# A change to a kernel

A Trainium2 kernel in Tile for eight cores. Each change is traced through the code before it is run; then its result is given, and at the end why.

## The inputs

From the reference program:

~~~python
kernel_name = 'mk_seq_preln_d1_jaxref_r4_5b733f'
~~~

The reference program's inputs, by name, type and shape, before any split over the cores:

~~~text
L0_attn_x: bfloat16 [1, 4096, 256]
L0_attn_w_qkv: bfloat16 [256, 768]
L0_attn_w_out: bfloat16 [256, 256]
L0_ffn_Wg: bfloat16 [8, 256, 256]
L0_ffn_Wu: bfloat16 [8, 256, 256]
L0_ffn_Wd: bfloat16 [8, 256, 256]
L0_ffn_Wr: bfloat16 [256, 8]
L0_ffn_temperature: bfloat16 [1]
~~~

## The kernel

This version passes the check below.

~~~python
import math
import numpy as np
import ml_dtypes
from concourse import bass, mybir
from concourse.libnrt import PhysicalAddress, get_fabric, logical_to_physical_core_id
A = mybir.AluOpType
F = mybir.ActivationFunctionType
X = mybir.AxisListType.X
BF = mybir.dt.bfloat16
F32 = mybir.dt.float32
POOL = mybir.EngineType.Pool
SP = mybir.EngineType.SP
NCORE = 8
TOK = 512
NT = 4
D = 256
H = 16
HD = 16
NE = 8
LOWER = 0.5 - math.log(4.0 / 3.0)
UPPER = 0.5
CENTER = 1.0 / math.e
M = HD + 1
def input_shard_spec():
    return {"L0_attn_x": (None, ("core_a", "core_b", "hbm"), None)}
def _tables():
    half = HD // 2
    inv = (1.0 / 10000.0 ** (np.arange(half, dtype=np.float32) / half)).astype(np.float32)
    fr = np.arange(NCORE * TOK, dtype=np.float32)[:, None] * inv[None, :]
    scale = float(HD ** (-0.25))
    cos = np.cos(fr) * scale
    sin = np.sin(fr) * scale
    cs = np.concatenate([cos, cos, -sin, sin], axis=1)
    cs = cs.reshape(NCORE, NT, 128, 32).transpose(0, 2, 1, 3).reshape(NCORE, 128, NT * 32)
    sel = np.zeros((NCORE, 128, NCORE), np.float32)
    for r in range(NCORE):
        sel[r, :, :r] = 1.0
    percore = np.concatenate([cs, sel], axis=2).astype(ml_dtypes.bfloat16)
    p = np.arange(128)
    ident = np.eye(128)
    caus = (p[:, None] <= p[None, :]) * 1.0
    block = (p[:, None] // HD == np.arange(8 * M)[None, :] // M) * 1.0
    neg = np.where(p[:, None] > p[None, :], -1e30, 0.0)
    cst = np.concatenate([ident, caus, neg, block], axis=1).astype(ml_dtypes.bfloat16)
    par = np.stack([(p // 16) % 2 == 0, (p // 16) % 2 == 1], axis=1)
    tri = np.broadcast_to((np.arange(8)[None, :] < np.arange(8)[:, None]).reshape(1, 64), (128, 64))
    f32c = np.concatenate([par, tri], axis=1).astype(np.float32)
    return percore, cst, f32c
def _zip(*gens):
    gens = [[g, n] for g, n in gens]
    while gens:
        for item in list(gens):
            for _ in range(item[1]):
                try:
                    next(item[0])
                except StopIteration:
                    gens.remove(item)
                    break
def _run(g):
    for _ in g:
        pass
def kernel(tc, ins, outs):
    nc = tc.nc
    V, S, P, T = nc.vector, nc.scalar, nc.gpsimd, nc.tensor
    x_d, out_d = ins["L0_attn_x"], outs[0]
    percore, cst_np, f32_np = _tables()
    t_pc = nc.inline_tensor(percore, name="t_percore")
    t_cst = nc.inline_tensor(cst_np, name="t_cst")
    t_f32 = nc.inline_tensor(f32_np, name="t_f32")
    wsc = nc.dram_tensor("wsc", [2, NE, 256], BF)
    G8 = [list(range(8))]
    with (
        tc.sbuf_pool(name="sb", bufs=1) as sb,
        tc.sbuf_pool(name="wk", bufs=3) as wk,
        tc.psum_pool(name="mm", bufs=6) as mm,
        tc.psum_pool(name="ac", bufs=2) as ac,
    ):
        xs = sb.tile([128, NT, D], BF, name="xs")
        x_v = x_d[0].rearrange("(c p) d -> p c d", p=128)
        for h in range(2):
            nc.sync.dma_start(out=xs[:, 2 * h : 2 * h + 2], in_=x_v[:, 2 * h : 2 * h + 2])
        cst = sb.tile([128, 3 * 128 + 8 * M], BF, name="cst")
        nc.scalar.dma_start(out=cst[:], in_=t_cst[:, :])
        wqkv = sb.tile([128, 2, 768], BF, name="wqkv")
        nc.scalar.dma_start(out=wqkv[:], in_=ins["L0_attn_w_qkv"].rearrange("(k p) f -> p k f", p=128))
        S.preload_act_table_set("natural_log_exp_and_others")
        pid = nc.scalar.partition_id()
        pc = sb.tile([128, NT * 32 + 8], BF, name="pc")
        nc.scalar.dma_start(out=pc[:], in_=t_pc[bass.ds(pid, 1)].rearrange("o p f -> p (o f)"))
        f32c = sb.tile([128, 66], F32, name="f32c")
        nc.sync.dma_start(out=f32c[:], in_=t_f32[:, :])
        wout = sb.tile([128, 2, D], BF, name="wout")
        nc.sync.dma_start(out=wout[:], in_=ins["L0_attn_w_out"].rearrange("(k p) f -> p k f", p=128))
        wr = sb.tile([128, 2, NE], BF, name="wr")
        nc.sync.dma_start(out=wr[:], in_=ins["L0_ffn_Wr"].rearrange("(k p) f -> p k f", p=128))
        tmp_d = ins["L0_ffn_temperature"]
        temp = sb.tile([128, 1], BF, name="temp")
        nc.sync.dma_start(out=temp[:], in_=tmp_d[:].unsqueeze(0).broadcast_to([128, 1]))
        wg = sb.tile([128, NE, 2, 256], BF, name="wg")
        wu = sb.tile([128, NE, 2, 256], BF, name="wu")
        wd = sb.tile([128, NE, 2, 256], BF, name="wd")
        for t, n, s in ((wg, "L0_ffn_Wg", 0), (wu, "L0_ffn_Wu", 0), (wg, "L0_ffn_Wg", 4), (wu, "L0_ffn_Wu", 4)):
            for e in range(s, s + 4, 2):
                nc.sync.dma_start(out=t[:, e : e + 2], in_=ins[n][e : e + 2].rearrange("e (k p) f -> p e k f", p=128))
        for e in range(0, NE, 2):
            nc.sync.dma_start(
                out=wd[:, e : e + 2], in_=ins["L0_ffn_Wd"][e : e + 2].rearrange("e (k p) f -> p e k f", p=128)
            )
        ident = cst[:, 0:128]
        caus = cst[:, 128:256]
        neg = cst[:, 256:384]
        block = cst[:, 384 : 384 + 8 * M]
        par = f32c[:, 0:2]
        tri = f32c[:, 2:66]
        sel = pc[:, NT * 32 : NT * 32 + 8]
        pcv = pc[:, 0 : NT * 32].rearrange("p (c f) -> p c f", f=32)
        wz = sb.tile([128, 512], BF, name="wz")
        V.memset(wz[:], 0.0)
        def warmup(bank, n):
            for _ in range(n):
                T.matmul(bank, wz[:, 0:128], wz[:], start=True, stop=True, skip_group_check=True)
        vext = sb.tile([128, NT, H, M], BF, name="vext")
        V.memset(vext[:], 1.0)
        mhalf = sb.tile([128, 2], F32, name="mhalf")
        V.memset(mhalf[:], -0.5)
        cb = sb.tile([128, 1], F32, name="cb")
        V.memset(cb[:], 0.5 - CENTER)
        eps = sb.tile([128, 1], F32, name="eps")
        V.memset(eps[:], 1e-5)
        xnT = sb.tile([128, 2, TOK], BF, name="xnT")
        kf = sb.tile([128, NT, 256], BF, name="kf")
        qT = sb.tile([128, 2, TOK], BF, name="qT")
        kTm = sb.tile([128, 2, 2, TOK], BF, name="kTm")
        kvl = sb.tile([128, NT, 2, 8 * M], BF, name="kvl")
        tot = sb.tile([128, 2, 8 * M], F32, name="tot")
        cmp_ = sb.tile([128, 2 * M], BF, name="cmp")
        every = sb.tile([128, 8, 2 * M], BF, name="every")
        kvg = sb.tile([128, 2, 8 * M], BF, name="kvg")
        attnT = sb.tile([128, 2, TOK], BF, name="attnT")
        x2 = sb.tile([128, NT, D], F32, name="x2")
        xn2T = sb.tile([128, 2, TOK], BF, name="xn2T")
        lg = sb.tile([128, NT, NE], F32, name="lg")
        hs = sb.tile([128, NE, 2, TOK], BF, name="hs")
        xo = sb.tile([128, NT, D], BF, name="xo")
        wbc = sb.tile([128, 2, NE, 256], BF, name="wbc")
        gath = sb.tile([128, NT, NCORE, D], BF, name="gath")
        rt_ = sb.tile([128, 1], F32, name="rtmp")
        def hsl(h):
            return slice(h * 256, (h + 1) * 256)
        def csl(c):
            return slice(c * 128, (c + 1) * 128)
        mv1 = sb.tile([128, NT, 2], F32, name="mv1")
        rs1 = sb.tile([128, NT], F32, name="rs1")
        def ln1_stats(c):
            st = wk.tile([128, 6], F32, name="st", bufs=4)
            V.bn_stats(out=st[:], in_=xs[:, c])
            return st
        def ln1_aggr(c, st):
            V.bn_aggr(out=mv1[:, c], in_=st[:])
        def ln1_rstd(h):
            hc = slice(2 * h, 2 * h + 2)
            S.activation(out=rs1[:, hc], in_=mv1[:, hc, 1], func=F.Ln, bias=eps[:])
            S.activation(out=rs1[:, hc], in_=rs1[:, hc], func=F.Exp, scale=-0.5)
        def ln1_norm(c):
            xn = wk.tile([128, D], BF, name="xn", bufs=4)
            V.tensor_scalar(
                out=xn[:], in0=xs[:, c], scalar1=mv1[:, c, 0:1], scalar2=rs1[:, c : c + 1],
                op0=A.subtract, op1=A.mult,
            )
            return xn
        def xt(h, xns):
            tp = mm.tile([128, 2, 2, 128], BF, name="tp", tag="mm")
            for i in range(2):
                for k in range(2):
                    T.transpose(tp[:, k, i], xns[i][:, k * 128 : (k + 1) * 128], ident)
            return tp
        def xt_evac(h, tp, copy):
            copy(out=xnT[:, :, hsl(h)], in_=tp[:].rearrange("p k c t -> p k (c t)"))
        def proj(h, col, name, pool=mm, tag="mm"):
            ps = pool.tile([128, 2, 256], F32, name=name, tag=tag)
            for i in range(2):
                for k in range(2):
                    T.matmul(
                        ps[:, i], xnT[:, k, csl(2 * h + i)], wqkv[:, k, col : col + 256],
                        start=(i == 0 and k == 0), stop=k == 1, skip_group_check=True,
                    )
            return ps
        def raw_evac(ps, nm, split=False):
            raw = wk.tile([128, 2, 256], BF, name="raw" + nm)
            if split:
                S.copy(raw[:, 0], ps[:, 0])
                S.copy(raw[:, 1], ps[:, 1])
            else:
                S.copy(raw[:], ps[:])
            return raw
        def rope_m1(raw, h, nm, eng, split=False):
            m1 = wk.tile([128, 2, 256], BF, name="m1" + nm)
            for cs in ((slice(0, 1), slice(1, 2)) if split else (slice(0, 2),)):
                n = cs.stop - cs.start
                eng.tensor_tensor(
                    out=m1[:, cs].rearrange("p c (h j) -> p c h j", j=16),
                    in0=raw[:, cs].rearrange("p c (h j) -> p c h j", j=16),
                    in1=pcv[:, 2 * h + cs.start : 2 * h + cs.stop, 0:16].unsqueeze(2).broadcast_to([128, n, 16, 16]),
                    op=A.mult,
                )
            return m1
        def rope_m2(raw, h, nm, eng):
            m2 = wk.tile([128, 2, 256], BF, name="m2" + nm)
            for i in range(2):
                eng.tensor_tensor(
                    out=m2[:, i].rearrange("p (h s j) -> p h s j", s=2, j=8),
                    in0=raw[:, i].rearrange("p (h s j) -> p h s j", s=2, j=8)[:, :, ::-1, :],
                    in1=pcv[:, 2 * h + i, 16:32]
                    .rearrange("p (s j) -> p s j", s=2)
                    .unsqueeze(1)
                    .broadcast_to([128, 16, 2, 8]),
                    op=A.mult,
                )
            return m2
        def rope_add(m1, m2, nm):
            xr = wk.tile([128, 2, 256], BF, name="xr" + nm)
            V.tensor_tensor(out=xr[:], in0=m1[:], in1=m2[:], op=A.add)
            return xr
        def rope_exp(xr, nm):
            ex = wk.tile([128, 2, 256], BF, name="ex" + nm)
            S.activation(out=ex[:], in_=xr[:], func=F.Exp)
            return ex
        def elu_p1(xr):
            p1 = wk.tile([128, 2, 256], BF, name="p1", bufs=4)
            V.tensor_scalar(out=p1[:], in0=xr[:], scalar1=1.0, scalar2=None, op0=A.add)
            return p1
        def elu_min(ex):
            V.tensor_scalar(out=ex[:], in0=ex[:], scalar1=1.0, scalar2=None, op0=A.min)
        def elu_max(p1, ex, dst):
            V.tensor_tensor(out=dst, in0=p1[:], in1=ex[:], op=A.max)
        def vevac(ps, h):
            S.copy(vext[:, 2 * h : 2 * h + 2, :, 0:16], ps[:].rearrange("p c (h m) -> p c h m", m=16))
        blk2 = block.unsqueeze(1).broadcast_to([128, 2, 8 * M])
        def state(c, kvs, last):
            for hf in range(2):
                T.matmul(
                    kvs[:, hf], kf[:, c, hf * 128 : (hf + 1) * 128],
                    vext[:, c, hf * 8 : hf * 8 + 8].rearrange("p h m -> p (h m)"),
                    start=(c == 0 and hf == 0), stop=c == last, skip_group_check=True,
                )
        def prefix(c, kvs):
            V.tensor_tensor(out=kvl[:, c], in0=kvs[:], in1=blk2, op=A.mult)
        def compact():
            with nc.allow_low_precision(reason="one non-zero term per sum"):
                V.tensor_reduce(
                    out=cmp_[:].rearrange("p (a m) -> p a m", m=M),
                    in_=tot[:].rearrange("p a (h m) -> p a m h", m=M),
                    axis=X,
                    op=A.add,
                )
        selid = sb.tile([128, NCORE, 128], BF, name="selid")
        def recv_init():
            P.tensor_tensor(
                out=selid[:],
                in0=ident.unsqueeze(1).broadcast_to([128, NCORE, 128]),
                in1=sel.unsqueeze(2).broadcast_to([128, NCORE, 128]),
                op=A.mult,
            )
        def recv_sum(bank):
            for r in range(NCORE):
                T.matmul(
                    bank[:, 0 : 2 * M], selid[:, r], every[:, r],
                    start=r == 0, stop=r == NCORE - 1, skip_group_check=True,
                )
        def recv_expand(bank):
            V.tensor_tensor(
                out=kvg[:].rearrange("p a (h m) -> p a h m", m=M),
                in0=bank[:, 0 : 2 * M].rearrange("p (a m) -> p a m", m=M).unsqueeze(2).broadcast_to([128, 2, 8, M]),
                in1=block.rearrange("p (h m) -> p h m", m=M).unsqueeze(1).broadcast_to([128, 2, 8, M]),
                op=A.mult,
            )
        def q_rope_t(ms, qps, first):
            for k in range(2):
                for i in range(2):
                    T.matmul(
                        qps[:, k, csl(i)], ms[:, i, k * 128 : (k + 1) * 128], ident,
                        start=(first and k == 0 and i == 0), stop=not first, skip_group_check=True,
                    )
        def q_exp(qps):
            ex = wk.tile([128, 2, 256], BF, name="exq")
            S.activation(out=ex[:], in_=qps[:], func=F.Exp)
            return ex
        def q_max(h, qps, ex):
            V.scalar_tensor_tensor(
                out=qT[:, :, hsl(h)], in0=qps[:], scalar=1.0, in1=ex[:], op0=A.add, op1=A.max
            )
        def kt_mask(h, kraw):
            for e in range(2):
                P.tensor_scalar(
                    out=kTm[:, e, :, hsl(h)], in0=kraw[:], scalar1=par[:, e : e + 1], scalar2=None, op0=A.mult
                )
        def tr4(src, h, nm, tp=None):
            if tp is None:
                tp = mm.tile([128, 2, 2, 128], BF, name=nm, tag="mm")
            for k in range(2):
                for i in range(2):
                    T.transpose(tp[:, k, i], src[:, 2 * h + i, k * 128 : (k + 1) * 128], ident)
            return tp[:].rearrange("p k c t -> p k (c t)")
        def kt_evac(h, tp, e):
            S.activation(out=kTm[:, e, :, hsl(h)], in_=tp, func=F.Copy, scale=par[:, e : e + 1])
        def sbank():
            at = wk.tile([128, 4, 4, 128], BF, name="at", bufs=3)
            return at, []
        def sneg(sm, n, neg_too):
            n4 = neg.unsqueeze(1).broadcast_to([128, 4, 128])
            for _ in range(n):
                sp = mm.tile([128, 4, 128], F32, name="sp", tag="mm")
                if neg_too:
                    T.matmul(sp[:], ident, n4, start=True, stop=False, skip_group_check=True)
                sm[1].append(sp)
        def smul(c, sm, nact):
            sps = sm[1]
            for hf in range(2):
                for e in range(2):
                    for j in range(4):
                        pr = slice(32 * j, 32 * j + 32)
                        T.matmul(
                            sps[j][:, hf * 2 + e], kTm[pr, e, hf, csl(c)], qT[pr, hf, csl(c)],
                            start=(j >= nact and hf == 0 and e == 0), stop=(hf == 1 and e == 1), skip_group_check=True,
                        )
        def smat(c, nact):
            sm = sbank()
            sneg(sm, nact, True)
            sneg(sm, 4 - nact, False)
            smul(c, sm, nact)
            return sm
        def vmask(sm, j):
            V.tensor_tensor(
                out=sm[0][:, j], in0=sm[1][j][:], in1=caus.unsqueeze(1).broadcast_to([128, 4, 128]), op=A.mult
            )
        def amask(sm, j):
            S.activation(out=sm[0][:, j], in_=sm[1][j][:], func=F.Relu)
        def avmat(c, at, js, first, last=False):
            for n, j in enumerate(js):
                for hf in range(2):
                    for e in range(2):
                        h = hf * 8 + j * 2 + e
                        T.matmul(
                            avs[c][:, h], at[:, j, hf * 2 + e], vext[:, c, h],
                            start=first, stop=last and n == len(js) - 1 and hf == 1 and e == 1, skip_group_check=True,
                        )
                        first = False
        def inter(c, av, kv, last=False):
            for hf in range(2):
                T.matmul(
                    av[:, hf * 8 : hf * 8 + 8].rearrange("p h m -> p (h m)"), qT[:, hf, csl(c)], kv[:, hf],
                    start=False, stop=last, skip_group_check=True,
                )
        def norm_max(c):
            dn = wk.tile([128, H], F32, name="dn")
            V.tensor_scalar(out=dn[:], in0=avs[c][:, :, 16], scalar1=1e-6, scalar2=None, op0=A.max)
            return dn
        def norm_rec(dn):
            V.reciprocal(out=dn[:], in_=dn[:])
        def norm_mul(c, dn):
            a = wk.tile([128, H, HD], BF, name="attn")
            V.tensor_tensor(
                out=a[:], in0=avs[c][:, :, 0:16], in1=dn[:].unsqueeze(2).broadcast_to([128, H, HD]), op=A.mult
            )
            return a[:].rearrange("p h m -> p (h m)")
        avs = [None] * NT
        def av_all(c, sm):
            avs[c] = ac.tile([128, H, M], F32, name="av", tag="ac")
            avmat(c, sm[0], (0, 3), True)
            inter(c, avs[c], kvl[:, c])
            inter(c, avs[c], kvg)
            avmat(c, sm[0], (1, 2), False, True)
        def att_tr(c, a, pool=ac, tag="ac"):
            tp = pool.tile([128, 2, 128], BF, name="tpa", tag=tag)
            for k in range(2):
                T.transpose(tp[:, k], a[:, k * 128 : (k + 1) * 128], ident)
            return tp
        def att_ev(c, tp):
            S.copy(attnT[:, :, csl(c)], tp[:])
        def att_t(c, a):
            att_ev(c, att_tr(c, a, mm, "mm"))
        def oproj(c, pool=mm, tag="mm"):
            po = pool.tile([128, D], F32, name="po", tag=tag)
            T.matmul(po[:], ident, xs[:, c], start=True, stop=False)
            for hf in range(2):
                T.matmul(po[:], attnT[:, hf, csl(c)], wout[:, hf], start=False, stop=hf == 1)
            return po
        mv2 = sb.tile([128, NT, 2], F32, name="mv2")
        rs2 = sb.tile([128, NT], F32, name="rs2")
        nm2 = sb.tile([128, NT], F32, name="nm2")
        def resid(c, po):
            S.copy(x2[:, c], po[:])
        rsa = [sb.tile([128, 1], F32, name=f"rsa{c}") for c in range(2)]
        def ln2_stat(c, po):
            st = wk.tile([128, 6], F32, name="st2")
            V.bn_stats(out=st[:], in_=po[:])
            V.bn_aggr(out=mv2[:, c], in_=st[:])
        def ln2_rstd_one(c):
            lv = wk.tile([128, 1], F32, name="lv")
            S.activation(out=lv[:], in_=mv2[:, c, 1:2], func=F.Ln, bias=eps[:])
            S.activation(out=rsa[c][:], in_=lv[:], func=F.Exp, scale=-0.5)
        def ln2_stats(cs, pos):
            sts = []
            for po in pos:
                st = wk.tile([128, 6], F32, name="st2")
                V.bn_stats(out=st[:], in_=po[:])
                sts.append(st)
            for c, st in zip(cs, sts):
                V.bn_aggr(out=mv2[:, c], in_=st[:])
            return slice(cs[0], cs[-1] + 1)
        def ln2_rstd_act(sl):
            S.activation(out=rs2[:, sl], in_=mv2[:, sl, 1], func=F.Ln, bias=eps[:])
            S.activation(out=rs2[:, sl], in_=rs2[:, sl], func=F.Exp, scale=-0.5)
        def ln2_rstd_pool(sl):
            V.tensor_scalar(out=rs2[:, sl], in0=mv2[:, sl, 1], scalar1=1e-5, scalar2=None, op0=A.add)
            P.tensor_tensor(out=rs2[:, sl], in0=rs2[:, sl], in1=mhalf[:], op=A.pow)
        def ln2(c, po):
            xn2 = wk.tile([128, D], BF, name="xn2", bufs=4)
            V.tensor_scalar(
                out=xn2[:], in0=po[:], scalar1=mv2[:, c, 0:1], scalar2=rsa[c][:],
                op0=A.subtract, op1=A.mult,
            )
            return xn2
        def ln2_bias(sl):
            V.scalar_tensor_tensor(
                out=nm2[:, sl], in0=mv2[:, sl, 0], scalar=-1.0, in1=rs2[:, sl], op0=A.mult, op1=A.mult
            )
        def ln2_act(c, po):
            xn2 = wk.tile([128, D], BF, name="xn2", bufs=4)
            S.activation(
                out=xn2[:], in_=po[:], func=F.Identity, scale=rs2[:, c : c + 1], bias=nm2[:, c : c + 1]
            )
            return xn2
        def ln2_t(c, xn2, tp):
            for k in range(2):
                T.transpose(tp[:, k, c % 2], xn2[:, k * 128 : (k + 1) * 128], ident)
        def ln2_evac(h, tp):
            S.copy(xn2T[:, :, hsl(h)], tp[:].rearrange("p k c t -> p k (c t)"))
        def logits(h, pool, tag):
            pl = pool.tile([128, 2, NE], F32, name="pl", tag=tag)
            for i in range(2):
                for k in range(2):
                    T.matmul(
                        pl[:, i], xn2T[:, k, csl(2 * h + i)], wr[:, k],
                        start=(i == 0 and k == 0), stop=k == 1, skip_group_check=True,
                    )
            return pl
        def logits_evac(h, pl):
            V.tensor_scalar(
                out=lg[:, 2 * h : 2 * h + 2], in0=pl[:], scalar1=rt_[:], scalar2=0.5, op0=A.mult, op1=A.mult
            )
        def gu_mm(h, e, mid=None):
            g = mm.tile([128, 2, 256], F32, name="g", tag="mm")
            u = mm.tile([128, 2, 256], F32, name="u", tag="mm")
            for t, w in ((g, wg), (u, wu)):
                for i in range(2):
                    for k in range(2):
                        T.matmul(
                            t[:, i], w[:, e, k, i * 128 : (i + 1) * 128], xn2T[:, k, hsl(h)],
                            start=(i == 0 and k == 0), stop=k == 1, skip_group_check=True,
                        )
                if t is g and mid is not None:
                    mid()
            return g, u
        def gu_silu(u):
            h, e, pool, g, up = u
            sg = wk.tile([128, 2, 256], BF, name="sg")
            S.activation(out=sg[:], in_=g[:], func=F.Silu)
            u.append(sg)
        def gu_ucopy(u):
            us = wk.tile([128, 2, 256], BF, name="us")
            S.copy(us[:], u[4][:])
            u[4] = us
        def gu_mul(u):
            h, e, pool, g, up, sg = u
            (P if pool else V).tensor_tensor(out=hs[:, e, :, hsl(h)], in0=up[:], in1=sg[:], op=A.mult)
        def wmul(h, e, eng):
            eng.tensor_tensor(
                out=hs[:, e, :, hsl(h)], in0=hs[:, e, :, hsl(h)],
                in1=wbc[:, h, e].unsqueeze(1).broadcast_to([128, 2, 256]), op=A.mult,
            )
        def router(h):
            def rt(name, dt=F32):
                return sb.tile([128, 2, NE], dt, name=f"{name}{h}")
            inh, d1, w0, zz, th, rk = (rt(n) for n in ("inh", "d1", "w0", "zz", "th", "rk"))
            wb = rt("wb", BF)
            t = sb.tile([128, 2, 2, NE], F32, name=f"t{h}")
            u = sb.tile([128, 2, 2, NE], F32, name=f"u{h}")
            pw = sb.tile([128, 2, NE, NE], F32, name=f"pw{h}")
            pe = sb.tile([128, 2, NE, NE], F32, name=f"pe{h}")
            s1 = sb.tile([128, 2], F32, name=f"s1{h}")
            s2 = sb.tile([128, 2], F32, name=f"s2{h}")
            dj = d1[:].unsqueeze(2).broadcast_to([128, 2, NE, NE])
            de = d1[:].unsqueeze(3).broadcast_to([128, 2, NE, NE])
            trib = tri.rearrange("p (e j) -> p e j", j=8).unsqueeze(1).broadcast_to([128, 2, NE, NE])
            S.activation(out=th[:], in_=lg[:, 2 * h : 2 * h + 2], func=F.Tanh)
            S.activation(out=d1[:], in_=th[:], func=F.Abs, scale=0.5, bias=cb[:])
            S.activation(out=t[:, 0], in_=d1[:], func=F.Tanh, scale=-5.0)
            S.activation(out=t[:, 1], in_=d1[:], func=F.Tanh, scale=-0.5 / 0.3)
            yield
            V.tensor_scalar(out=inh[:], in0=th[:], scalar1=0.5, scalar2=0.5, op0=A.mult, op1=A.add)
            yield
            V.tensor_tensor(out=pe[:], in0=dj, in1=de, op=A.is_equal)
            P.tensor_tensor(out=pe[:], in0=pe[:], in1=trib, op=A.mult)
            yield
            V.tensor_scalar(out=u[:], in0=t[:], scalar1=-1.0, scalar2=1.0, op0=A.mult, op1=A.add)
            yield
            V.tensor_tensor(out=pw[:], in0=dj, in1=de, op=A.is_lt)
            P.tensor_tensor(out=pw[:], in0=pw[:], in1=pe[:], op=A.add)
            yield
            V.reciprocal(out=u[:], in_=u[:])
            yield
            V.tensor_scalar(out=zz[:], in0=inh[:], scalar1=LOWER, scalar2=None, op0=A.is_ge)
            yield
            V.scalar_tensor_tensor(out=t[:], in0=t[:], scalar=1.0, in1=u[:], op0=A.add, op1=A.mult)
            yield
            V.scalar_tensor_tensor(out=zz[:], in0=inh[:], scalar=UPPER, in1=zz[:], op0=A.is_le, op1=A.mult)
            yield
            V.tensor_tensor(out=w0[:], in0=t[:, 0], in1=zz[:], op=A.mult)
            yield
            V.tensor_reduce(out=rk[:], in_=pw[:], axis=X, op=A.add)
            yield
            V.tensor_reduce(out=s1[:], in_=w0[:], axis=X, op=A.add)
            yield
            V.scalar_tensor_tensor(out=rk[:], in0=rk[:], scalar=1.5, in1=t[:, 1], op0=A.is_lt, op1=A.mult)
            yield
            V.tensor_scalar(out=s1[:], in0=s1[:], scalar1=1e-8, scalar2=None, op0=A.is_lt)
            yield
            V.tensor_tensor(out=rk[:], in0=rk[:], in1=s1[:].unsqueeze(2).broadcast_to([128, 2, NE]), op=A.mult)
            yield
            V.tensor_tensor(out=w0[:], in0=w0[:], in1=rk[:], op=A.add)
            yield
            V.tensor_reduce(out=s2[:], in_=w0[:], axis=X, op=A.add)
            yield
            V.tensor_scalar(out=s2[:], in0=s2[:], scalar1=1e-8, scalar2=None, op0=A.max)
            yield
            V.reciprocal(out=s2[:], in_=s2[:])
            yield
            V.tensor_tensor(out=wb[:], in0=w0[:], in1=s2[:].unsqueeze(2).broadcast_to([128, 2, NE]), op=A.mult)
            wbs[h] = wb
        wbs = [None, None]
        def weights(h, wb):
            tpw = ac.tile([NE, 2, 128], BF, name="tpw", tag="ac")
            wT = sb.tile([NE, 256], BF, name=f"wT{h}")
            for c in range(2):
                T.transpose(tpw[:, c], wb[:, c], ident)
            S.copy(wT[:], tpw[:].rearrange("e c t -> e (c t)"))
            nc.sync.dma_start(out=wsc[h], in_=wT[:])
            nc.sync.dma_start(out=wbc[:, h], in_=wsc[h].unsqueeze(0).broadcast_to([128, NE, 256]))
        def down_mm(c, pool, tag):
            y = pool.tile([128, D], F32, name="yo", tag=tag)
            for e in range(NE):
                for i in range(2):
                    T.matmul(
                        y[:], hs[:, e, i, csl(c)], wd[:, e, i],
                        start=(e == 0 and i == 0), stop=(e == NE - 1 and i == 1), skip_group_check=True,
                    )
            return y
        def down_ev(c, y):
            V.tensor_tensor(out=xo[:, c], in0=y[:], in1=x2[:, c], op=A.add)
        def send_out(cc, c):
            ov = out_d[0].rearrange("(r c p) d -> p c r d", p=128, c=NT)
            for arm in tc.SwitchCoreId([POOL, SP], n=128):
                r = arm.logical % 8
                if r == 0:
                    nc.sync.dma_start(out=ov[:, c, 0], in_=xo[:, c])
                    cc.wait_inc(cc.sems[1 + c], 7 * 8, acquire=[gath[:, c, 1:8]])
                    nc.sync.dma_start(out=ov[:, c, 1:8], in_=gath[:, c, 1:8])
                else:
                    dst = PhysicalAddress.from_phys(
                        logical_to_physical_core_id(arm.logical - r, arm.node_id_4), node_id=arm.node_id_4
                    )
                    mask = get_fabric().get_dma_mask(arm.pa.rid, int(arm.pa.se_id), dst.rid, int(dst.se_id))
                    engs = [i for i in range(16) if mask >> i & 1][-8:]
                    cc.remote_dma(
                        gath[:, c, r], xo[:, c], remote_sem=cc.sems[1 + c], pid=dst.pnc,
                        routing_id=dst.rid, dma_engine_mask=sum(1 << i for i in engs),
                    )
        def S_copy(out, in_):
            S.copy(out, in_)
        def body(cc):
            wbk = mm.tile([128, 512], F32, name="warm", tag="mm")
            warmup(wbk[:], 8)
            st = [ln1_stats(0), ln1_stats(1)]
            ln1_aggr(0, st[0])
            ln1_aggr(1, st[1])
            ln1_rstd(0)
            st += [ln1_stats(2), ln1_stats(3)]
            ln1_aggr(2, st[2])
            xn = [ln1_norm(0)]
            ln1_aggr(3, st[3])
            xn.append(ln1_norm(1))
            ln1_rstd(1)
            recv_init()
            tpa = xt(0, xn[0:2])
            xt_evac(0, tpa, S_copy)
            xn += [ln1_norm(2), ln1_norm(3)]
            tpb = xt(1, xn[2:4])
            xt_evac(1, tpb, V.tensor_copy)
            kp0 = proj(0, 256, "kp")
            rk0 = raw_evac(kp0, "k", True)
            kp1 = proj(1, 256, "kp")
            vp0 = proj(0, 512, "vp")
            vp1 = proj(1, 512, "vp")
            qp0 = proj(0, 0, "qp")
            qp1 = proj(1, 0, "qp")
            rk1 = raw_evac(kp1, "k")
            m10, m20 = rope_m1(rk0, 0, "k", V, True), rope_m2(rk0, 0, "k", V)
            m11 = rope_m1(rk1, 1, "k", V)
            xk0 = rope_add(m10, m20, "k")
            m21 = rope_m2(rk1, 1, "k", V)
            vevac(vp0, 0)
            ek0 = rope_exp(xk0, "k")
            pk0 = elu_p1(xk0)
            xk1 = rope_add(m11, m21, "k")
            rq0 = raw_evac(qp0, "q")
            ek1 = rope_exp(xk1, "k")
            rq1 = raw_evac(qp1, "q")
            elu_min(ek0)
            pk1 = elu_p1(xk1)
            elu_max(pk0, ek0, kf[:, 0:2])
            vevac(vp1, 1)
            mq0 = rope_m1(rq0, 0, "q", P)
            mq1 = rope_m1(rq1, 1, "q", P)
            kvt = ac.tile([128, 2, 8 * M], F32, name="kvt", tag="ac")
            kvb = ac.tile([128, 512], F32, name="kvs", tag="ac")
            kvs = kvb[:, 0 : 16 * M].rearrange("p (a m) -> p a m", a=2)
            warmup(wbk[:], 3)
            state(0, kvs, 2)
            state(0, kvt, 3)
            state(1, kvt, 3)
            tk0 = tr4(kf, 0, "tpk")
            nq0 = rope_m2(rq0, 0, "q", V)
            elu_min(ek1)
            V.reciprocal(out=rt_[:], in_=temp[:])
            elu_max(pk1, ek1, kf[:, 2:4])
            qps0 = mm.tile([128, 2, 256], F32, name="qps", tag="mm")
            q_rope_t(nq0, qps0, True)
            q_rope_t(mq0, qps0, False)
            eq0 = q_exp(qps0)
            nq1 = rope_m2(rq1, 1, "q", V)
            prefix(1, kvs)
            state(2, kvt, 3)
            state(3, kvt, 3)
            tk1 = tr4(kf, 1, "tpk")
            state(1, kvs, 2)
            kt_evac(0, tk0, 0)
            kt_evac(0, tk0, 1)
            V.tensor_tensor(out=tot[:], in0=kvt[:], in1=blk2, op=A.mult)
            elu_min(eq0)
            compact()
            inc = cc.remote_dma_broadcast_einops(every[:], cmp_[:], remote_sem=cc.sems[0], repeat="R p f -> S p R f")
            qps1 = mm.tile([128, 2, 256], F32, name="qps", tag="mm")
            q_rope_t(nq1, qps1, True)
            q_rope_t(mq1, qps1, False)
            q_max(0, qps0, eq0)
            eq1 = q_exp(qps1)
            kraw1 = wk.tile([128, 2, 256], BF, name="kraw", bufs=1)
            S.copy(kraw1[:], tk1)
            kt_mask(1, kraw1)
            s0 = smat(0, 2)
            prefix(2, kvs)
            state(2, kvs, 2)
            elu_min(eq1)
            amask(s0, 0)
            vmask(s0, 3)
            amask(s0, 1)
            vmask(s0, 2)
            s1 = sbank()
            sneg(s1, 1, True)
            cc.wait_inc(cc.sems[0], inc, acquire=[every[:]])
            rb = kvb[:, 512 - 2 * M : 512]
            recv_sum(rb)
            sneg(s1, 2, True)
            sneg(s1, 1, False)
            smul(1, s1, 3)
            recv_expand(rb)
            prefix(3, kvs)
            avs[0] = ac.tile([128, H, M], F32, name="av", tag="ac")
            avmat(0, s0[0], (3, 0, 2, 1), True)
            inter(0, avs[0], kvg, True)
            amask(s1, 0)
            amask(s1, 1)
            vmask(s1, 3)
            amask(s1, 2)
            d0 = norm_max(0)
            norm_rec(d0)
            wb2 = mm.tile([128, 512], F32, name="warm2", tag="mm")
            warmup(wb2[:], 2)
            a0 = norm_mul(0, d0)
            q_max(1, qps1, eq1)
            av_all(1, s1)
            tpa0 = att_tr(0, a0)
            att_ev(0, tpa0)
            d1 = norm_max(1)
            norm_rec(d1)
            s2 = smat(2, 3)
            a1 = norm_mul(1, d1)
            tpa1 = att_tr(1, a1)
            att_ev(1, tpa1)
            po0 = oproj(0, ac, "ac")
            vmask(s2, 3)
            amask(s2, 0)
            ln2_stat(0, po0)
            amask(s2, 1)
            ln2_rstd_one(0)
            po1 = oproj(1, ac, "ac")
            warmup(wb2[:], 4)
            ln2_stat(1, po1)
            n0 = ln2(0, po0)
            ln2_rstd_one(1)
            amask(s2, 2)
            n1 = ln2(1, po1)
            resid(0, po0)
            resid(1, po1)
            tpA = mm.tile([128, 2, 2, 128], BF, name="tp2", tag="mm")
            s3 = sbank()
            sneg(s3, 2, True)
            ln2_t(0, n0, tpA)
            sneg(s3, 2, False)
            ln2_t(1, n1, tpA)
            smul(3, s3, 2)
            V.tensor_copy(out=xn2T[:, :, hsl(0)], in_=tpA[:].rearrange("p k c t -> p k (c t)"))
            vmask(s3, 3)
            amask(s3, 0)
            vmask(s3, 2)
            amask(s3, 1)
            lut = sb.tile([128, 1], BF, name="lut")
            S.activation(out=lut[:], in_=s3[0][:, 1, 0, 0:1], func=F.Silu)
            def U(h, e, pool=False, mid=None):
                return [h, e, pool, *gu_mm(h, e, mid)]
            def step(g, n):
                for _ in range(n):
                    next(g, None)
            u0 = U(0, 0)
            gu_silu(u0)
            av_all(2, s2)
            av_all(3, s3)
            d2 = norm_max(2)
            norm_rec(d2)
            d3 = norm_max(3)
            a2 = norm_mul(2, d2)
            norm_rec(d3)
            u1 = U(0, 1)
            tpa2 = att_tr(2, a2)
            att_ev(2, tpa2)
            a3 = norm_mul(3, d3)
            gu_mul(u0)
            tpa3 = att_tr(3, a3)
            att_ev(3, tpa3)
            gu_silu(u1)
            L0 = logits(0, mm, "mm")
            logits_evac(0, L0)
            r0 = router(0)
            pos = []
            def oprojs():
                pos.append(oproj(2, ac, "ac"))
                pos.append(oproj(3, ac, "ac"))
            u2 = U(0, 2, mid=oprojs)
            po2, po3 = pos
            gu_mul(u1)
            step(r0, 1)
            sB = ln2_stats((2, 3), (po2, po3))
            ln2_rstd_pool(sB)
            gu_silu(u2)
            step(r0, 3)
            gu_mul(u2)
            step(r0, 1)
            u3 = U(0, 3)
            ln2_bias(slice(2, 4))
            n2 = ln2_act(2, po2)
            gu_silu(u3)
            step(r0, 4)
            gu_mul(u3)
            u4 = U(0, 4)
            gu_silu(u4)
            n3 = ln2_act(3, po3)
            step(r0, 6)
            gu_mul(u4)
            u5 = U(0, 5, True)
            gu_silu(u5)
            tpB = mm.tile([128, 2, 2, 128], BF, name="tp2", tag="mm")
            ln2_t(2, n2, tpB)
            ln2_t(3, n3, tpB)
            step(r0, 4)
            ln2_evac(1, tpB)
            gu_ucopy(u5)
            gu_mul(u5)
            step(r0, 2)
            u6 = U(0, 6)
            L1 = logits(1, mm, "mm")
            logits_evac(1, L1)
            gu_silu(u6)
            step(r0, 9)
            r1 = router(1)
            step(r1, 1)
            resid(2, po2)
            resid(3, po3)
            gu_mul(u6)
            step(r1, 2)
            u7 = U(0, 7)
            gu_silu(u7)
            step(r1, 4)
            gu_mul(u7)
            v0 = U(1, 0, True)
            weights(0, wbs[0])
            gu_silu(v0)
            gu_ucopy(v0)
            gu_mul(v0)
            step(r1, 5)
            v1 = U(1, 1)
            gu_silu(v1)
            step(r1, 2)
            gu_mul(v1)
            step(r1, 2)
            v2 = U(1, 2)
            gu_silu(v2)
            step(r1, 2)
            gu_mul(v2)
            step(r1, 9)
            v3 = U(1, 3)
            gu_silu(v3)
            gu_mul(v3)
            v4 = U(1, 4, True)
            gu_silu(v4)
            gu_ucopy(v4)
            weights(1, wbs[1])
            gu_mul(v4)
            v5 = U(1, 5)
            gu_silu(v5)
            wmul(0, 0, V)
            gu_mul(v5)
            v6 = U(1, 6)
            gu_silu(v6)
            wmul(0, 1, V)
            wmul(0, 2, V)
            gu_mul(v6)
            v7 = U(1, 7)
            gu_silu(v7)
            for e in range(3, NE):
                wmul(0, e, P if e > 5 else V)
            gu_mul(v7)
            y = [down_mm(0, ac, "ac"), down_mm(1, ac, "ac")]
            down_ev(0, y[0])
            for e in range(NE):
                wmul(1, e, P if e > 5 else V)
                if e == 2:
                    down_ev(1, y[1])
            y += [down_mm(2, mm, "mm"), down_mm(3, mm, "mm")]
            for c in range(2, NT):
                down_ev(c, y[c])
        with tc.collective(replica_groups=G8, shared_outs=[every[:], gath[:]], sems=1 + NT) as cc:
            with tc.manual_schedule(engines={mybir.EngineType.PE, mybir.EngineType.Activation, mybir.EngineType.DVE}):
                body(cc)
            for c in range(NT):
                send_out(cc, c)
~~~

## The check

Each version is built for the chip and then run in the instruction-level simulator with its race detector on. The run must end, and the outputs must be finite and agree with the reference within bounds. A version can fail by a data race, a semaphore race, a deadlock, NaN or inf, wrong values, a read of memory that it has not written, or a refusal by the build. The simulator fills memory that was never written with NaN and refuses most reads of bytes that still belong to an earlier tile. Tile gives a tile its slot at its first write; tiles of one tag take their slots in the order in which the code first writes them, while other ready work may be reordered; a deadlock over slots is found when the kernel is built.

## Change 1, to the kernel above

~~~diff
--- before.py
+++ after.py
@@ -38,9 +38,10 @@
     percore = np.concatenate([cs, sel], axis=2).astype(ml_dtypes.bfloat16)
     p = np.arange(128)
     ident = np.eye(128)
-    caus = (p[:, None] <= p[None, :]) * 1.0
+    q = np.arange(64)
+    caus = ((p % 64)[:, None] <= q[None, :]) * 1.0
     block = (p[:, None] // HD == np.arange(8 * M)[None, :] // M) * 1.0
-    neg = np.where(p[:, None] > p[None, :], -1e30, 0.0)
+    neg = np.where((p % 64)[:, None] > q[None, :], -1e30, 0.0)
     cst = np.concatenate([ident, caus, neg, block], axis=1).astype(ml_dtypes.bfloat16)
     par = np.stack([(p // 16) % 2 == 0, (p // 16) % 2 == 1], axis=1)
     tri = np.broadcast_to((np.arange(8)[None, :] < np.arange(8)[:, None]).reshape(1, 64), (128, 64))
@@ -79,7 +80,7 @@
         x_v = x_d[0].rearrange("(c p) d -> p c d", p=128)
         for h in range(2):
             nc.sync.dma_start(out=xs[:, 2 * h : 2 * h + 2], in_=x_v[:, 2 * h : 2 * h + 2])
-        cst = sb.tile([128, 3 * 128 + 8 * M], BF, name="cst")
+        cst = sb.tile([128, 256 + 8 * M], BF, name="cst")
         nc.scalar.dma_start(out=cst[:], in_=t_cst[:, :])
         wqkv = sb.tile([128, 2, 768], BF, name="wqkv")
         nc.scalar.dma_start(out=wqkv[:], in_=ins["L0_attn_w_qkv"].rearrange("(k p) f -> p k f", p=128))
@@ -107,9 +108,9 @@
                 out=wd[:, e : e + 2], in_=ins["L0_ffn_Wd"][e : e + 2].rearrange("e (k p) f -> p e k f", p=128)
             )
         ident = cst[:, 0:128]
-        caus = cst[:, 128:256]
-        neg = cst[:, 256:384]
-        block = cst[:, 384 : 384 + 8 * M]
+        caus = cst[:, 128:192]
+        neg = cst[:, 192:256]
+        block = cst[:, 256 : 256 + 8 * M]
         par = f32c[:, 0:2]
         tri = f32c[:, 2:66]
         sel = pc[:, NT * 32 : NT * 32 + 8]
@@ -132,6 +133,7 @@
         qT = sb.tile([128, 2, TOK], BF, name="qT")
         kTm = sb.tile([128, 2, 2, TOK], BF, name="kTm")
         kvl = sb.tile([128, NT, 2, 8 * M], BF, name="kvl")
+        kva = sb.tile([128, NT, 2, 8 * M], BF, name="kva")
         tot = sb.tile([128, 2, 8 * M], F32, name="tot")
         cmp_ = sb.tile([128, 2 * M], BF, name="cmp")
         every = sb.tile([128, 8, 2 * M], BF, name="every")
@@ -243,6 +245,15 @@
                     vext[:, c, hf * 8 : hf * 8 + 8].rearrange("p h m -> p (h m)"),
                     start=(c == 0 and hf == 0), stop=c == last, skip_group_check=True,
                 )
+        def state_a(c, bank):
+            for hf in range(2):
+                T.matmul(
+                    bank[:, hf], kf[0:64, c, hf * 128 : (hf + 1) * 128],
+                    vext[0:64, c, hf * 8 : hf * 8 + 8].rearrange("p h m -> p (h m)"),
+                    start=hf == 0, stop=True, skip_group_check=True,
+                )
+        def prefix_a(c, bank):
+            V.tensor_tensor(out=kva[:, c], in0=bank[:], in1=blk2, op=A.mult)
         def prefix(c, kvs):
             V.tensor_tensor(out=kvl[:, c], in0=kvs[:], in1=blk2, op=A.mult)
         def compact():
@@ -291,7 +302,7 @@
             )
         def kt_mask(h, kraw):
             for e in range(2):
-                P.tensor_scalar(
+                V.tensor_scalar(
                     out=kTm[:, e, :, hsl(h)], in0=kraw[:], scalar1=par[:, e : e + 1], scalar2=None, op0=A.mult
                 )
         def tr4(src, h, nm, tp=None):
@@ -304,47 +315,58 @@
         def kt_evac(h, tp, e):
             S.activation(out=kTm[:, e, :, hsl(h)], in_=tp, func=F.Copy, scale=par[:, e : e + 1])
         def sbank():
-            at = wk.tile([128, 4, 4, 128], BF, name="at", bufs=3)
+            at = wk.tile([128, 4, 2, 4, 64], BF, name="at", bufs=2)
             return at, []
         def sneg(sm, n, neg_too):
-            n4 = neg.unsqueeze(1).broadcast_to([128, 4, 128])
+            n8 = neg.unsqueeze(1).broadcast_to([128, 8, 64])
             for _ in range(n):
-                sp = mm.tile([128, 4, 128], F32, name="sp", tag="mm")
+                sp = mm.tile([128, 2, 4, 64], F32, name="sp", tag="mm")
                 if neg_too:
-                    T.matmul(sp[:], ident, n4, start=True, stop=False, skip_group_check=True)
+                    T.matmul(
+                        sp[:].rearrange("p c g t -> p (c g) t"), ident, n8,
+                        start=True, stop=False, skip_group_check=True,
+                    )
                 sm[1].append(sp)
-        def smul(c, sm, nact):
+        def smul(h, sm, nact):
             sps = sm[1]
-            for hf in range(2):
-                for e in range(2):
-                    for j in range(4):
-                        pr = slice(32 * j, 32 * j + 32)
-                        T.matmul(
-                            sps[j][:, hf * 2 + e], kTm[pr, e, hf, csl(c)], qT[pr, hf, csl(c)],
-                            start=(j >= nact and hf == 0 and e == 0), stop=(hf == 1 and e == 1), skip_group_check=True,
-                        )
-        def smat(c, nact):
-            sm = sbank()
-            sneg(sm, nact, True)
-            sneg(sm, 4 - nact, False)
-            smul(c, sm, nact)
-            return sm
+            for i in range(2):
+                for hf in range(2):
+                    for e in range(2):
+                        for s in range(2):
+                            t0 = (2 * h + i) * 128 + s * 64
+                            for j in range(4):
+                                pr = slice(32 * j, 32 * j + 32)
+                                T.matmul(
+                                    sps[j][s * 64 : s * 64 + 64, i, hf * 2 + e],
+                                    kTm[pr, e, hf, t0 : t0 + 64], qT[pr, hf, t0 : t0 + 64],
+                                    start=(j >= nact and i == 0 and hf == 0 and e == 0),
+                                    stop=(i == 1 and hf == 1 and e == 1), skip_group_check=True,
+                                )
         def vmask(sm, j):
             V.tensor_tensor(
-                out=sm[0][:, j], in0=sm[1][j][:], in1=caus.unsqueeze(1).broadcast_to([128, 4, 128]), op=A.mult
+                out=sm[0][:, j].rearrange("p c g t -> p (c g) t"), in0=sm[1][j][:].rearrange("p c g t -> p (c g) t"),
+                in1=caus.unsqueeze(1).broadcast_to([128, 8, 64]), op=A.mult,
             )
         def amask(sm, j):
             S.activation(out=sm[0][:, j], in_=sm[1][j][:], func=F.Relu)
-        def avmat(c, at, js, first, last=False):
-            for n, j in enumerate(js):
+        def avmat(c, at, s, js, first):
+            pr = slice(64 * s, 64 * s + 64)
+            for j in js:
                 for hf in range(2):
                     for e in range(2):
                         h = hf * 8 + j * 2 + e
                         T.matmul(
-                            avs[c][:, h], at[:, j, hf * 2 + e], vext[:, c, h],
-                            start=first, stop=last and n == len(js) - 1 and hf == 1 and e == 1, skip_group_check=True,
+                            avs[c][pr, h], at[pr, j, c % 2, hf * 2 + e], vext[pr, c, h],
+                            start=first, stop=False, skip_group_check=True,
                         )
                         first = False
+        def inter_a(c):
+            for hf in range(2):
+                T.matmul(
+                    avs[c][64:128, hf * 8 : hf * 8 + 8].rearrange("p h m -> p (h m)"),
+                    qT[:, hf, c * 128 + 64 : c * 128 + 128], kva[:, c, hf],
+                    start=hf == 0, stop=False, skip_group_check=True,
+                )
         def inter(c, av, kv, last=False):
             for hf in range(2):
                 T.matmul(
@@ -364,12 +386,15 @@
             )
             return a[:].rearrange("p h m -> p (h m)")
         avs = [None] * NT
-        def av_all(c, sm):
-            avs[c] = ac.tile([128, H, M], F32, name="av", tag="ac")
-            avmat(c, sm[0], (0, 3), True)
-            inter(c, avs[c], kvl[:, c])
-            inter(c, avs[c], kvg)
-            avmat(c, sm[0], (1, 2), False, True)
+        def av_intra(c, sm, pool, tag, js=(3, 0, 1, 2)):
+            avs[c] = pool.tile([128, H, M], F32, name="av", tag=tag)
+            avmat(c, sm[0], 0, js, True)
+            inter_a(c)
+            avmat(c, sm[0], 1, js, False)
+        def av_inter(c):
+            if c:
+                inter(c, avs[c], kvl[:, c])
+            inter(c, avs[c], kvg, True)
         def att_tr(c, a, pool=ac, tag="ac"):
             tp = pool.tile([128, 2, 128], BF, name="tpa", tag=tag)
             for k in range(2):
@@ -434,6 +459,8 @@
         def ln2_t(c, xn2, tp):
             for k in range(2):
                 T.transpose(tp[:, k, c % 2], xn2[:, k * 128 : (k + 1) * 128], ident)
+        def ln2_evac_one(c, tp, copy):
+            copy(out=xn2T[:, :, csl(c)], in_=tp[:, :, c % 2])
         def ln2_evac(h, tp):
             S.copy(xn2T[:, :, hsl(h)], tp[:].rearrange("p k c t -> p k (c t)"))
         def logits(h, pool, tag):
@@ -653,80 +680,78 @@
             qps1 = mm.tile([128, 2, 256], F32, name="qps", tag="mm")
             q_rope_t(nq1, qps1, True)
             q_rope_t(mq1, qps1, False)
+            kab = ac.tile([128, 2, 8 * M], F32, name="kab", tag="ac")
+            state_a(0, kab)
             q_max(0, qps0, eq0)
             eq1 = q_exp(qps1)
             kraw1 = wk.tile([128, 2, 256], BF, name="kraw", bufs=1)
             S.copy(kraw1[:], tk1)
-            kt_mask(1, kraw1)
-            s0 = smat(0, 2)
+            s0 = sbank()
+            sneg(s0, 3, True)
+            sneg(s0, 1, False)
+            smul(0, s0, 3)
+            prefix_a(0, kab)
             prefix(2, kvs)
             state(2, kvs, 2)
-            elu_min(eq1)
+            state_a(1, kab)
             amask(s0, 0)
             vmask(s0, 3)
             amask(s0, 1)
-            vmask(s0, 2)
-            s1 = sbank()
-            sneg(s1, 1, True)
+            amask(s0, 2)
+            prefix_a(1, kab)
             cc.wait_inc(cc.sems[0], inc, acquire=[every[:]])
             rb = kvb[:, 512 - 2 * M : 512]
             recv_sum(rb)
-            sneg(s1, 2, True)
-            sneg(s1, 1, False)
-            smul(1, s1, 3)
             recv_expand(rb)
             prefix(3, kvs)
-            avs[0] = ac.tile([128, H, M], F32, name="av", tag="ac")
-            avmat(0, s0[0], (3, 0, 2, 1), True)
-            inter(0, avs[0], kvg, True)
-            amask(s1, 0)
-            amask(s1, 1)
-            vmask(s1, 3)
-            amask(s1, 2)
+            av_intra(0, s0, mm, "mm")
+            av_inter(0)
+            av_intra(1, s0, ac, "ac")
+            av_inter(1)
             d0 = norm_max(0)
             norm_rec(d0)
-            wb2 = mm.tile([128, 512], F32, name="warm2", tag="mm")
-            warmup(wb2[:], 2)
+            elu_min(eq1)
             a0 = norm_mul(0, d0)
+            d1 = norm_max(1)
+            norm_rec(d1)
+            kab = ac.tile([128, 2, 8 * M], F32, name="kab", tag="ac")
+            state_a(2, kab)
+            a1 = norm_mul(1, d1)
             q_max(1, qps1, eq1)
-            av_all(1, s1)
+            kt_mask(1, kraw1)
+            s2 = sbank()
+            sneg(s2, 2, True)
             tpa0 = att_tr(0, a0)
             att_ev(0, tpa0)
-            d1 = norm_max(1)
-            norm_rec(d1)
-            s2 = smat(2, 3)
-            a1 = norm_mul(1, d1)
+            sneg(s2, 1, True)
+            sneg(s2, 1, False)
+            po0 = oproj(0, mm, "mm")
             tpa1 = att_tr(1, a1)
             att_ev(1, tpa1)
-            po0 = oproj(0, ac, "ac")
-            vmask(s2, 3)
+            smul(1, s2, 3)
+            ln2_stat(0, po0)
+            prefix_a(2, kab)
+            po1 = oproj(1, ac, "ac")
+            state_a(3, kab)
             amask(s2, 0)
-            ln2_stat(0, po0)
-            amask(s2, 1)
             ln2_rstd_one(0)
-            po1 = oproj(1, ac, "ac")
-            warmup(wb2[:], 4)
             ln2_stat(1, po1)
             n0 = ln2(0, po0)
             ln2_rstd_one(1)
+            amask(s2, 1)
+            prefix_a(3, kab)
+            n1 = ln2(1, po1)
+            vmask(s2, 3)
             amask(s2, 2)
-            n1 = ln2(1, po1)
+            av_intra(2, s2, mm, "mm")
+            tpA = mm.tile([128, 2, 2, 128], BF, name="tp2", tag="mm")
+            ln2_t(0, n0, tpA)
+            ln2_t(1, n1, tpA)
+            V.tensor_copy(out=xn2T[:, :, hsl(0)], in_=tpA[:].rearrange("p k c t -> p k (c t)"))
             resid(0, po0)
             resid(1, po1)
-            tpA = mm.tile([128, 2, 2, 128], BF, name="tp2", tag="mm")
-            s3 = sbank()
-            sneg(s3, 2, True)
-            ln2_t(0, n0, tpA)
-            sneg(s3, 2, False)
-            ln2_t(1, n1, tpA)
-            smul(3, s3, 2)
-            V.tensor_copy(out=xn2T[:, :, hsl(0)], in_=tpA[:].rearrange("p k c t -> p k (c t)"))
-            vmask(s3, 3)
-            amask(s3, 0)
-            vmask(s3, 2)
-            amask(s3, 1)
             lut = sb.tile([128, 1], BF, name="lut")
-            S.activation(out=lut[:], in_=s3[0][:, 1, 0, 0:1], func=F.Silu)
+            S.activation(out=lut[:], in_=s2[0][:, 2, 0, 0, 0:1], func=F.Silu)
             def U(h, e, pool=False, mid=None):
                 return [h, e, pool, *gu_mm(h, e, mid)]
             def step(g, n):
@@ -734,8 +759,9 @@
                     next(g, None)
             u0 = U(0, 0)
             gu_silu(u0)
-            av_all(2, s2)
-            av_all(3, s3)
+            av_inter(2)
+            av_intra(3, s2, ac, "ac")
+            av_inter(3)
             d2 = norm_max(2)
             norm_rec(d2)
             d3 = norm_max(3)
~~~

### Trace

1. Hunks in order.
 - `_tables`: `caus` and `neg` become [128, 64], indexed by `p % 64`; `cst` becomes 256 + 136 columns and its slices move.
 - New SBUF tile `kva` [128, 4, 2, 136] BF.
 - New `state_a`/`prefix_a`: PE writes a `kab` bank, DVE writes `kva`.
 - `kt_mask` moves from P to V.
 - `at` is [128, 4, 2, 4, 64] with 2 bufs; `sp` is [128, 2, 4, 64]; `smul`, `vmask` and `avmat` work on 64-token pieces.
 - `inter_a`, `av_intra` and `av_inter` replace `av_all`; `ln2_evac_one` is unused.
 - The body is reordered: `kab` in tag `ac` twice, `avs[0]`, `avs[2]` and `po0` in tag `mm`, `s1`, `s3` and `wb2` gone.

2. Constants. The concat gives ident 0:128, caus 128:192, neg 192:256, block 256:392. The slices read exactly those, and `blk2` and `recv_expand` take the new `block`. For key p=70 and query column 6, p%64=6<=6 keeps the diagonal; column 5 is masked. That is right for both 64-partition halves.

3. Space. `kva` adds 4*2*136*2 = 2176 B per partition. `at` stays 4096 B a buffer and loses one buffer, and `cst` loses 128 columns. SBUF use falls. An `sp` tile is 2*4*64*4 = 2048 B, one bank; `kab` is 1088 B.

4. Are the score start flags right? For j<3 (`nact`=3) the `neg` matmul with `start=True` covers 512 columns and 128 partitions, so the later products add. For j=3 nothing is seeded. Trip i=0, hf=0, e=0, s=0 starts on partitions 0:64; the s=1 trip starts on 64:128. The Trainium skill's PSUM page states that a starting matmul clears its 2 KiB bank only over the quadrants it writes, so the second start leaves quadrants 0 and 1 alone. The last trip i=1, g=3 finds clear bits in its columns and overwrites. Every element of bank 3 is written: 2 halves, 2 chunks, 4 groups, 64 columns.

5. Do row tiles collide there? The four j values use rows 32j and four different banks. Within one j, s=0 and s=1 use one row tile and two column tiles at 0 and 64, which that page allows in one bank on disjoint partitions. Operands are [32, 64] stationary and [32, 64] moving, starting at legal partitions 0/32/64/96; the output starts at 0 or 64.

6. The masks. `amask` handles j=0,1,2, which had `neg`; relu turns about -1e30 into 0. `vmask(…, 3)` multiplies by `caus` broadcast to [128, 8, 64]; one operand is in PSUM and one in SBUF, which is legal on DVE. Both `s0` and `s2` have all four j masked before their `avmat`. Nothing is masked twice.

7. `av_intra` by hand for c=1. `avmat` s=0, j=3 first: `start=True` on partitions 0:64 clears quadrants 0 and 1; the other 15 heads have clear bits and overwrite. `inter_a` hf=0 starts on 64:128, hf=1 overwrites columns 136:272. `avmat` s=1 passes `first=False` and adds onto set bits. `av_inter` then adds `kvl` and `kvg` over all 128 partitions, and all columns are set by then. Mathematically, queries 64..127 of a chunk get the first 64 keys through `kva`, their own 64 causally, and earlier chunks through `kvl`. Chunk 0 omits `kvl` by `if c:`, and `kvl[:, 0]` is never written, so no NaN is read.

8. Question: do s=0 (rows 0:64) and s=1 (rows 64:128) of `avmat` meet in one bank as different row tiles? They write different quadrants (0-1 against 2-3); the measured collision is per bank × quadrant. Between them stand the two full-row `inter_a` matmuls of 136 columns each, using both row groups, and the TensorE page gives matmuls in-order start and end. For quadrants 2-3, `inter_a` and s=1 share rows 64:128, so they are not disjoint row tiles running side by side.

9. `kva` writers and reuse of `kab`. `state_a(0, kab)`, `prefix_a(0, kab)`, `state_a(1, kab)`, `prefix_a(1, kab)`: each `state_a` has `start=hf == 0`, so the bank restarts and hf=1 overwrites. The rewrite of bytes that DVE reads is a WAR within one tile, which Tile orders. `kva[:, 0]` and `[:, 1]` precede `av_intra(0)` and `(1)`; `prefix_a(2)` and `(3)` stand before `av_intra(2)`. `kf[0:64]` for both halves was written earlier by `elu_max`.

10. Slots of `ac` (2).
 - `kvt`, `kvb` fill it. `kab` takes `kvt`'s slot after `tot`, earlier on DVE.
 - `avs[1]` takes `kab`'s after `prefix_a(1)`.
 - The second `kab` takes `kvb`'s after `prefix(3, kvs)`.
 - `tpa0` needs `norm_mul(1, d1)`, which stands before it. `tpa1` follows `att_ev(0)`, and `po1` follows `att_ev(1)`, both in that same slot, since `kab` lives to `prefix_a(3)`.
 - `avs[3]` takes `kab`'s slot, `tpa2` takes `po1`'s after `resid(1, po1)`. `tpa3`, `po2`, `po3` follow `att_ev` and `norm_mul(3)`.

 Each release stands earlier in the written order than the write needing it, so no cycle appears.

11. Slots of `mm` (6). At `s0`: `qps1` is live; `tk0`, `qps0`, `tk1` are released by `kt_evac`, `q_max(0)` and the `kraw1` copy, all written earlier. `qps1` plus four `sp` is 5, and `avs[0]` makes 6. `s2`'s first three tiles find `s0`'s slots free after its masks, and its fourth takes `avs[0]`'s after `norm_mul(0)`; `qps1`'s is freed by `q_max(1)`. Four `s2` tiles plus `po0` is 5, then `avs[2]` and `tpA` come after the four `s2` masks. With `u0` the count is `po0`, `avs[2]`, `tpA`, g, u, that is 5. `U(0, 1)` finds `po0` and `tpA` freed.

12. Cross-engine order. DVE runs `elu_min(eq1)`, `q_max(1)`, `kt_mask(1)`, then `ln2_stat(0, po0)`. PE runs `oproj(0)` before `smul(1, s2, 3)`, so neither waits for a later instruction of the other. `oproj(0)` needs `att_ev(0)`, written before. `kt_mask` on V has SBUF bf16 input and an fp32 [P,1] scalar, which is legal. `smul(0)` needs only half 0 of `kTm` and `qT`.

13. Other reads. `recv_sum` starts in `kvb`'s bank after `state(2, kvs, 2)`; only bits are cleared, and `prefix(3)` reads intact data. The semaphore wait on `cc.sems[0]` is unchanged. `lut` reads `s2[0][:, 2, 0, 0, 0:1]`, shape [128, 1], written by `amask(s2, 2)`. No name `s3`, `wb2`, `smat` or `av_all` remains.

14. Weighing. No fault follows from the printed lines. `kva` is rounded to BF as `kvl` already is, so accuracy should barely move. The riskiest new access is the mixed row tiles in one `avs` bank, closed by `pr = slice(64 * s, 64 * s + 64)` separating their quadrants. The forecast is a pass.

Verdict before the run: it passes the check (chance of passing: 84 in 100).

### Result

The version passed the check.

## Why change 1 passed

A near version read memory that it had not written, or went out of bounds:

~~~text
concourse.bass_interp.WorkerFailure: Worker process crashed during simulation: 1 (exit code 1), 2 (exit code 1), 3 (exit code 1), 4 (exit code 1), 5 (exit code 1), 6 (exit code 1), 7 (exit code 1), 8 (exit code 1)
Worker 1 raised RuntimeError: Attempt to read data for sbuf tensor at_557 (id: 83) accessed memory that's uninitialized
(The other workers' errors are in this exception's `raised`, and on stderr.)
~~~

From that version to this one:

~~~diff
--- before.py
+++ after.py
@@ -743,6 +743,6 @@
             n1 = ln2(1, po1)
             vmask(s2, 3)
+            amask(s2, 2)
             av_intra(2, s2, mm, "mm")
-            amask(s2, 2)
             tpA = mm.tile([128, 2, 2, 128], BF, name="tp2", tag="mm")
             ln2_t(0, n0, tpA)
~~~

The easiest place to break is the chunk-2 mask order. `av_intra(2, s2, mm, "mm")` runs `avmat` with `js=(3, 0, 1, 2)`, so it reads `at[pr, j, c % 2, hf * 2 + e]` for all four `j`. Slice 2 has one writer, `amask(s2, 2)`, which stands directly before that call; slices 0, 1 and 3 are filled above it by `amask(s2, 0)`, `amask(s2, 1)` and `vmask(s2, 3)`.

The near version differs only in having `amask(s2, 2)` after the call. Tile draws a read-after-write edge only to a write issued before the read, so nothing there makes the matmul wait for that mask. With `bufs=2` and two `sbank()` calls, the `at` tile of `s2` does not reuse the one of `s0`, so slice 2 was never written. The message says "sbuf tensor at_557 ... accessed memory that's uninitialized", which, since the mask of `s2` slice 2 is the only line that moved, is the `s2` tile read by the `j=2` matmuls; it names neither instruction. The refusal is the check's rule on unwritten memory; the order comes from the code. On a chip (not run) the matmul would take whatever bytes lay there.

The trace in hindsight. The forecast was right. Step 6 decided it: "Both `s0` and `s2` have all four j masked before their `avmat`" is exactly what the near version breaks, and recounting gives 0, 1, 3, 2 for `s2` and 0, 3, 1, 2 for `s0`, each before its call. The byte counts 2176, 4096, 2048 and 1088 and the six `mm` and two `ac` slots recount. Step 14 ranked the row tiles in one `avs` bank as the riskiest access; the near run shows that the mask order was at least as fragile. The pass settles, at the build, that the slots of steps 10 and 11 do not deadlock, and, for the simulator, the start flags of steps 4 and 7. The row-tile question of step 8 remains unsettled for a chip (not run).

To carry over. When masks and the matmuls that consume them are reordered in a hand-scheduled body, list every slice index that the consumer loops over and find its writer above the call, because Tile orders a read only after writes issued before it.
